# A change to a kernel

A Trainium2 kernel in Tile for eight cores. Each change is traced through the code before it is run; then its result is given, and at the end why.

## The inputs

From the reference program:

~~~python
kernel_name = 'mk_adaln_d2_jaxref_r8_9ef1ff'
~~~

The reference program's inputs, by name, type and shape, before any split over the cores:

~~~text
L0_attn_x: bfloat16 [2, 1024, 128]
L0_attn_Wq: bfloat16 [128, 128]
L0_attn_bq: bfloat16 [128]
L0_attn_Wl: bfloat16 [128, 32]
L0_attn_bl: bfloat16 [32]
L0_attn_Wk: bfloat16 [32, 128]
L0_attn_bk: bfloat16 [128]
L0_attn_Wv: bfloat16 [32, 128]
L0_attn_bv: bfloat16 [128]
L0_attn_Wo: bfloat16 [128, 128]
L0_attn_bo: bfloat16 [128]
L0_ffn_router_w: bfloat16 [8, 128]
L0_ffn_w1_w: bfloat16 [8, 512, 128]
L0_ffn_w1_b: bfloat16 [8, 512]
L0_ffn_w2_w: bfloat16 [8, 128, 512]
L0_ffn_w2_b: bfloat16 [8, 128]
L0_ffn_wg_w: bfloat16 [8, 512, 128]
L0_ffn_wg_b: bfloat16 [8, 512]
L0_c: bfloat16 [2, 128]
L0_wmod: bfloat16 [128, 768]
L1_attn_Wq: bfloat16 [128, 128]
L1_attn_bq: bfloat16 [128]
L1_attn_Wk: bfloat16 [128, 128]
L1_attn_bk: bfloat16 [128]
L1_attn_Wv: bfloat16 [128, 128]
L1_attn_bv: bfloat16 [128]
L1_attn_Wo: bfloat16 [128, 128]
L1_attn_bo: bfloat16 [128]
L1_ffn_shared_w1: bfloat16 [512, 128]
L1_ffn_shared_w2: bfloat16 [128, 512]
L1_ffn_experts_w1: bfloat16 [8, 512, 128]
L1_ffn_experts_w2: bfloat16 [8, 128, 512]
L1_ffn_gate_w: bfloat16 [8, 128]
L1_c: bfloat16 [2, 128]
L1_wmod: bfloat16 [128, 768]
~~~

## The kernel

This version passes the check below.

~~~python
from concourse import mybir
import concourse.bass as bass
from concourse.kernels.custom_comms.mesh import tile_mesh_allgather_device
F32 = mybir.dt.float32
BF = mybir.dt.bfloat16
ACT = mybir.ActivationFunctionType
ALU = mybir.AluOpType
AX = mybir.AxisListType
GROUPS = [list(range(8))]
H = 16
SCALE = 8 ** -0.5
LIMIT = 60.0
NA = 4
I32 = mybir.dt.int32
def input_shard_spec():
    return {
        "L0_attn_x": ("core_a", None, None),
        "L0_c": ("core_a", None),
        "L1_c": ("core_a", None),
    }
def kernel(tc, ins, outs):
    nc = tc.nc
    V, S, P, T = nc.vector, nc.scalar, nc.gpsimd, nc.tensor
    out = outs[0]
    with tc.sbuf_pool(name="sb", bufs=1) as sb, \
            tc.sbuf_pool(name="wk", bufs=2) as wk, \
            tc.psum_pool(name="psc", bufs=2) as psc, \
            tc.psum_pool(name="psb", bufs=2) as psb, \
            tc.psum_pool(name="psm", bufs=2) as psm:
        EN = mybir.EngineType
        zz = sb.tile([128, 512], BF, name="zz")
        idb = sb.tile([128, 128], BF, name="idb")
        idf = sb.tile([128, 128], F32, name="idf")
        hm = sb.tile([128, H], F32, name="hm")
        hmb16 = sb.tile([128, H], BF, name="hmb16")
        ones = sb.tile([1, 512], BF, name="ones")
        epst = sb.tile([128, 1], F32, name="epst")
        vx = sb.tile([128, 8, H, 9], BF, name="vx")
        P.memset(epst[:], 1e-5)
        mh = sb.tile([128, 1], F32, name="mh")
        P.memset(mh[:], -0.5)
        P.memset(idb[:], 0.0)
        P.affine_select(out=idb[:], in_=idb[:], pattern=[[-1, 128]], compare_op=ALU.not_equal,
                        fill=1.0, base=0, channel_multiplier=1)
        P.memset(hm[:], 1.0)
        P.affine_select(out=hm[:], in_=hm[:], pattern=[[-8, H]], compare_op=ALU.is_ge,
                        fill=0.0, base=0, channel_multiplier=1)
        P.affine_select(out=hm[:], in_=hm[:], pattern=[[8, H]], compare_op=ALU.is_ge,
                        fill=0.0, base=7, channel_multiplier=-1)
        hms = sb.tile([128, H], F32, name="hms")
        P.tensor_scalar(hms[:], hm[:], SCALE, None, ALU.mult)
        def load(name, shape, eng, view=None, dst=None):
            t = dst
            if t is None:
                t = sb.tile(shape, BF, name="w_" + name)
                t = t[:]
            src = ins[name]
            if view == "col":
                src = src[:].unsqueeze(1)
            elif view == "cT":
                src = src[0:1, :].rearrange("o d -> d o")
            elif len(src.shape) == 1:
                src = src[:].unsqueeze(0)
            else:
                src = src[:, :]
            eng.dma_start(out=t, in_=src)
            return t
        SQ, AQ, PQ = nc.sync, nc.scalar, nc.gpsimd
        xk = sb.tile([128, 8, 128], BF, name="xk")
        xsrc = ins["L0_attn_x"][0].rearrange("(p t) d -> p t d", p=128)
        SQ.dma_start(out=xk[:], in_=xsrc)
        cT = [load("L0_c", [128, 1], AQ, "cT"), None]
        wmod = [load("L0_wmod", [128, 768], AQ), None]
        tc.keep_in_program_order(S.preload_act_table_set("natural_log_exp_and_others"))
        Wl0 = load("L0_attn_Wl", [128, 32], SQ)
        Wkv0 = sb.tile([32, 2, 128], BF, name="Wkv0")
        load("L0_attn_Wk", None, SQ, dst=Wkv0[:, 0, :])
        load("L0_attn_Wv", None, SQ, dst=Wkv0[:, 1, :])
        Wq0 = load("L0_attn_Wq", [128, 128], SQ)
        bq0 = load("L0_attn_bq", [128, 1], SQ, "col")
        bl0 = load("L0_attn_bl", [32, 1], SQ, "col")
        bv0 = load("L0_attn_bv", [128, 1], SQ, "col")
        Wo0 = load("L0_attn_Wo", [128, 128], SQ)
        bo0 = load("L0_attn_bo", [1, 128], SQ)
        rw0 = load("L0_ffn_router_w", [8, 128], SQ)
        cT[1] = load("L1_c", [128, 1], SQ, "cT")
        wmod[1] = load("L1_wmod", [128, 768], SQ)
        P.memset(vx[:, :, :, 8:9], 1.0)
        P.memset(idf[:], 0.0)
        P.affine_select(out=idf[:], in_=idf[:], pattern=[[-1, 128]], compare_op=ALU.not_equal,
                        fill=1.0, base=0, channel_multiplier=1)
        wgT = sb.tile([128, 1, 4096], BF, name="wgT")
        w1T = sb.tile([128, 1, 4096], BF, name="w1T")
        w2T = sb.tile([128, 4, 1024], BF, name="w2T")
        v1T = sb.tile([128, 1, 4608], BF, name="v1T")
        v2T = sb.tile([128, 4, 1152], BF, name="v2T")
        tr = SQ.dma_start_transpose
        tr(out=wgT[:], in_=ins["L0_ffn_wg_w"][:, :, :].rearrange("e f d -> (e f) d"))
        tr(out=w1T[:], in_=ins["L0_ffn_w1_w"][:, :, :].rearrange("e f d -> (e f) d"))
        tr(out=w2T[:], in_=ins["L0_ffn_w2_w"][:, :, :].rearrange("e d f -> (e d) f"))
        tr(out=v1T[:, :, 0:512], in_=ins["L1_ffn_shared_w1"][:, :])
        tr(out=v1T[:, :, 512:4608], in_=ins["L1_ffn_experts_w1"][:, :, :].rearrange("e f d -> (e f) d"))
        tr(out=v2T[:, :, 0:128], in_=ins["L1_ffn_shared_w2"][:, :])
        tr(out=v2T[:, :, 128:1152], in_=ins["L1_ffn_experts_w2"][:, :, :].rearrange("e d f -> (e d) f"))
        mods = [None, None]
        def modulation(l):
            e = sb.tile([128, 1], F32, name=f"ce{l}")
            S.activation(e[:], cT[l], ACT.Exp, scale=-1.0)
            yield
            V.tensor_scalar(e[:], e[:], 1.0, None, ALU.add)
            yield
            V.reciprocal(e[:], e[:])
            yield
            scf = sb.tile([128, 1], F32, name=f"scf{l}")
            V.tensor_tensor(scf[:], cT[l], e[:], ALU.mult)
            yield
            sc = sb.tile([128, 2], BF, name=f"sc{l}")
            V.tensor_copy(sc[:, 0:1], scf[:])
            yield
            V.tensor_tensor(sc[:, 1:2], scf[:], sc[:, 0:1], ALU.subtract)
            pm = psm.tile([128, 4, 2], F32, name="pm", tag="m")
            for i, ch in enumerate((0, 1, 3, 4)):
                T.matmul(pm[:, i, :], wmod[l][:, ch * 128:(ch + 1) * 128], sc[:], start=True, stop=True)
            yield
            mcol = sb.tile([128, 4], F32, name=f"mcol{l}")
            V.reduce_sum(mcol[:], pm[:], axis=AX.X)
            yield
            V.tensor_scalar(mcol[:].rearrange("p (a b) -> p a b", b=2)[:, :, 1], mcol[:].rearrange("p (a b) -> p a b", b=2)[:, :, 1],
                            1.0, None, ALU.add)
            mods[l] = (mcol, sc)
            yield
        def gates(l):
            mcol, sc = mods[l]
            scb = sb.tile([128, 2, 128], BF, name=f"scb{l}")
            V.tensor_copy(scb[:], sc[:].unsqueeze(2).to_broadcast([128, 2, 128]))
            pg = psm.tile([128, 2, 128], F32, name="pg", tag="m")
            for i, ch in enumerate((2, 5)):
                for j in range(2):
                    T.matmul(pg[:, i, :], scb[:, j, :], wmod[l][:, ch * 128:(ch + 1) * 128],
                             start=(j == 0), stop=(j == 1))
            gr = sb.tile([128, 2, 128], F32, name=f"gr{l}")
            V.tensor_copy(gr[:], pg[:])
            sg = sb.tile([128, 2, 128], F32, name=f"sg{l}")
            V.tensor_scalar(sg[:], gr[:], 0.0, 2.0, ALU.is_ge, ALU.mult)
            mg = sb.tile([128, 2, 128], F32, name=f"mg{l}")
            V.scalar_tensor_tensor(mg[:], gr[:], -1.0, gr[:], ALU.mult, ALU.max)
            V.tensor_scalar(mg[:], mg[:], 0.25, None, ALU.max)
            gab = sb.tile([128, 2, 128], F32, name=f"gab{l}")
            V.scalar_tensor_tensor(gab[:], sg[:], -1.0, mg[:], ALU.add, ALU.mult)
            mods[l] = (mcol, gab)
        st = sb.tile([128, 8, 6], F32, name="st0")
        mv = sb.tile([128, 8, 2], F32, name="mv0")
        r0 = sb.tile([128, 8], F32, name="r0")
        xnT = sb.tile([128, 8, 128], BF, name="xnT")
        kts = [sb.tile([128, 512], BF, name=f"kT{i}") for i in range(2)]
        xf = xnT[:].rearrange("p a b -> p (a b)")
        def warm(n):
            for _ in range(n):
                w = psc.tile([128, 512], F32, name="warm", tag="sc")
                T.matmul(w[:], zz[:, 0:128], zz[:], start=True, stop=True)
        nb = sb.tile([128, 8], F32, name="nb0")
        def stats(h):
            for i in range(h * 4, h * 4 + 4):
                V.bn_stats(st[:, i, :], xk[:, i, :])
                yield
            for i in range(h * 4, h * 4 + 4):
                V.bn_aggr(mv[:, i, :], st[:, i, :])
            sl = slice(h * 4, h * 4 + 4)
            S.activation(r0[:, sl], mv[:, sl, 1], ACT.Ln, bias=epst[:])
            S.activation(r0[:, sl], r0[:, sl], ACT.Exp, scale=-0.5)
            yield
        def normed(i, eng):
            xn = wk.tile([128, 128], BF, name="xn", bufs=8)
            if eng is S:
                S.activation(xn[:], xk[:, i, :], ACT.Identity, scale=r0[:, i:i + 1], bias=nb[:, i:i + 1])
            else:
                eng.tensor_scalar(xn[:], xk[:, i, :], mv[:, i, 0:1], r0[:, i:i + 1], ALU.subtract, ALU.mult)
            return xn
        region = tc.manual_schedule(engines={EN.PE, EN.DVE, EN.Activation})
        with region:
            V.memset(zz[:], 0.0)
            warm(6)
            pidp = nc.tensor.partition_id()
            own = nc.tensor.snap((pidp % 4) * 256)
            pidv = nc.vector.partition_id()
            V.memset(ones[:], 1.0)
            V.tensor_copy(hmb16[:], hm[:])
            warm(2)
            m0 = modulation(0)
            s0 = stats(0)
            for _ in range(5):
                next(m0)
                next(s0)
            next(m0)
            pwl = psm.tile([32, 128], BF, name="pwl", tag="m")
            T.transpose(pwl[:], Wl0, idb[:])
            warm(2)
            wlT = sb.tile([32, 128], BF, name="wlT")
            wkv = sb.tile([128, 2, 128], BF, name="wkv")
            wq = sb.tile([128, 128], BF, name="wq")
            s1 = stats(1)
            next(s1)
            next(s1)
            next(s1)
            V.scalar_tensor_tensor(nb[:, 0:4], mv[:, 0:4, 0], -1.0, r0[:, 0:4], ALU.mult, ALU.mult)
            xns = [normed(0, P), normed(1, V), normed(2, S), normed(3, S)]
            V.tensor_copy(wlT[:], pwl[:])
            next(s1)
            next(s1)
            next(m0)
            next(m0)
            pkv = psm.tile([128, 256], F32, name="pkvw", tag="m")
            T.matmul(pkv[:], wlT[:], Wkv0[:].rearrange("p a b -> p (a b)"), start=True, stop=True)
            px0 = psb.tile([128, 4, 128], BF, name="px", tag="ptx")
            for t in range(4):
                T.transpose(px0[:, t, :], xns[t][:], idb[:])
            mcol0 = mods[0][0]
            V.tensor_scalar(wkv[:].rearrange("p a b -> p (a b)"), pkv[:], mcol0[:, 1:2], None, ALU.mult)
            S.copy(xnT[:, 0:4, :], px0[:])
            V.scalar_tensor_tensor(nb[:, 4:8], mv[:, 4:8, 0], -1.0, r0[:, 4:8], ALU.mult, ALU.mult)
            xns = [normed(4, V), normed(5, V), normed(6, V), normed(7, S)]
            V.tensor_scalar(wq[:], Wq0, mcol0[:, 1:2], None, ALU.mult)
            sab = sb.tile([128, 1], BF, name="sab")
            V.tensor_copy(sab[:], mcol0[:, 0:1])
            warm(1)
            pk0 = psc.tile([128, 512], F32, name="pk", tag="sc")
            T.matmul(pk0[:], wkv[:, 0, :], xf[:, 0:512], start=True, stop=True)
            pvs = [psb.tile([128, 4, H, 8], F32, name="pvv", tag="ptx")]
            for i in range(4):
                T.matmul(pvs[0][:, i].rearrange("p h d -> p (h d)"), xnT[:, i, :], wkv[:, 1, :], start=True, stop=True)
            px1 = psb.tile([128, 4, 128], BF, name="px", tag="ptx")
            for t, xn in enumerate(xns):
                T.transpose(px1[:, t, :], xn[:], idb[:])
            V.tensor_copy(kts[0][:], pk0[:])
            S.copy(xnT[:, 4:8, :], px1[:])
            pcq = psm.tile([128, 1], F32, name="pcq", tag="m")
            T.matmul(pcq[:], Wq0, sab[:], start=True, stop=True)
            cq = sb.tile([128, 1], F32, name="cq")
            V.tensor_tensor(cq[:], pcq[:], bq0, ALU.add)
            pk1 = psc.tile([128, 512], F32, name="pk", tag="sc")
            T.matmul(pk1[:], wkv[:, 0, :], xf[:, 512:1024], start=True, stop=True)
            S.copy(kts[1][:], pk1[:])
            pq = psm.tile([128, 2, 128], F32, name="pq", tag="m")
            T.matmul(pq[:].rearrange("p a b -> p (a b)"), wq[:], xf[:, bass.ds(own, 256)], start=True, stop=True)
            qT = sb.tile([128, 2, 128], BF, name="qT")
            pvs.append(psb.tile([128, 4, H, 8], F32, name="pvv", tag="ptx"))
            for i in range(4):
                T.matmul(pvs[1][:, i].rearrange("p h d -> p (h d)"), xnT[:, 4 + i, :], wkv[:, 1, :], start=True, stop=True)
            qms = {}
            def mask_q(h):
                t = sb.tile([128, 2, 128], BF, name=f"qm{h}")
                V.tensor_scalar(t[:], qT[:], hm[:, h:h + 1], None, ALU.mult)
                qms[0, h], qms[1, h] = t[:, 0, :], t[:, 1, :]
            def scores(s, h):
                sc = psc.tile([128, 8, 128], F32, name="sc", tag="sc")
                for j in range(8):
                    T.matmul(sc[:, j, :], kts[j // 4][:, (j % 4) * 128:(j % 4) * 128 + 128], qms[s, h],
                             start=True, stop=True)
                return sc
            for h in range(2):
                t = sb.tile([128, 128], BF, name=f"qa{h}")
                V.tensor_scalar(t[:], pq[:, 0, :], cq[:], hms[:, h:h + 1], ALU.add, ALU.mult)
                qms[0, h] = t[:]
            scs = [scores(0, 0), scores(0, 1)]
            S.copy(vx[:, 0:4, :, 0:8], pvs[0][:])
            V.tensor_scalar(qT[:], pq[:], cq[:], SCALE, ALU.add, ALU.mult)
            mask_q(2)
            V.tensor_copy(vx[:, 4:8, :, 0:8], pvs[1][:])
            for h in range(3, 5):
                mask_q(h)
            def masks():
                for h in range(5, H):
                    mask_q(h)
                    if h > 5 or h % 2:
                        yield
                for h in range(2):
                    t = sb.tile([128, 128], BF, name=f"qb{h}")
                    V.tensor_scalar(t[:], qT[:, 1, :], hm[:, h:h + 1], None, ALU.mult)
                    qms[1, h] = t[:]
                yield
            w2b = load("L0_ffn_w2_b", [8, 128], PQ)
            Wq1 = load("L1_attn_Wq", [128, 128], PQ)
            Wk1 = load("L1_attn_Wk", [128, 128], PQ)
            Wv1 = load("L1_attn_Wv", [128, 128], PQ)
            Wo1 = load("L1_attn_Wo", [128, 128], PQ)
            bq1 = load("L1_attn_bq", [1, 128], PQ)
            bk1 = load("L1_attn_bk", [1, 128], PQ)
            bv1 = load("L1_attn_bv", [1, 128], PQ)
            bo1 = load("L1_attn_bo", [1, 128], PQ)
            rw1 = load("L1_ffn_gate_w", [8, 128], PQ)
            bgr = sb.tile([128, 128], BF, name="bgr")
            P.memset(bgr[:], 0.0)
            PQ.dma_start(out=bgr[0:32, :], in_=ins["L0_ffn_wg_b"][:, :].rearrange("e (c f) -> (e c) f", f=128))
            b1r = sb.tile([128, 128], BF, name="b1r")
            P.memset(b1r[:], 0.0)
            PQ.dma_start(out=b1r[0:32, :], in_=ins["L0_ffn_w1_b"][:, :].rearrange("e (c f) -> (e c) f", f=128))
            x1 = [sb.tile([128, 128], F32, name=f"x1{i}") for i in range(2)]
            h2f = [sb.tile([128, 128], F32, name=f"h2f{i}") for i in range(2)]
            h2a = sb.tile([128, 128], BF, name="h2a")
            h2b = sb.tile([128, 2, 128], BF, name="h2b")
            gate0 = [sb.tile([128, 8], F32, name=f"gate0{i}") for i in range(2)]
            oTs = [sb.tile([128, 128], BF, name=f"oT{i}") for i in range(2)]
            on = sb.tile([128, 2, H, 8], BF, name="on")
            flag = sb.tile([1, 1], I32, name="flag")
            late = {}
            def mod_T(x, mcol, ca, hf, s, early=False):
                st = wk.tile([128, 6], F32, name="mst")
                mv = wk.tile([128, 2], F32, name="mmv")
                V.bn_stats(st[:], x)
                V.bn_aggr(mv[:], st[:])
                r = wk.tile([128, 1], F32, name="mr")
                V.tensor_scalar(r[:], mv[:, 1:2], 1e-5, None, ALU.add)
                P.tensor_tensor(r[:], r[:], mh[:], ALU.pow)
                yield
                xn = wk.tile([128, 128], F32, name="mxn")
                V.tensor_scalar(xn[:], x, mv[:, 0:1], r[:], ALU.subtract, ALU.mult)
                yield
                p = psm.tile([128, 128], F32, name="pmt", tag="m")
                T.transpose(p[:], xn[:], idf[:])
                if not early:
                    S.activation(h2b[:, s, :], p[:], ACT.Identity, scale=mcol[:, ca + 1:ca + 2], bias=mcol[:, ca:ca + 1])
                V.tensor_scalar(hf, p[:], mcol[:, ca + 1:ca + 2], mcol[:, ca:ca + 1], ALU.mult, ALU.add)
                if early:
                    P.tensor_copy(h2a[:], hf)
                    P.tensor_copy(h2b[:, s, :], hf)
                yield
            def route(hf, rTt, gate, renorm, early=False):
                p = psm.tile([128, 8], F32, name="pr", tag="m")
                T.matmul(p[:], hf, rTt[:], start=True, stop=True)
                lg = wk.tile([128, 8], F32, name="lg")
                V.tensor_copy(lg[:], p[:])
                m8 = wk.tile([128, 8], F32, name="m8")
                V.max(m8[:], lg[:])
                ex = wk.tile([128, 8], F32, name="ex")
                sm = wk.tile([128, 1], F32, name="sm")
                V.tensor_scalar(ex[:], lg[:], m8[:, 0:1], None, ALU.subtract)
                yield
                if early:
                    S.activation(ex[:], ex[:], ACT.Exp)
                    yield
                else:
                    th = wk.tile([128, 8], F32, name="th")
                    S.activation(th[:], ex[:], ACT.Tanh, scale=0.5)
                    yield
                    V.tensor_scalar(ex[:], th[:], -1.0, 1.0, ALU.mult, ALU.add)
                    V.reciprocal(ex[:], ex[:])
                    V.scalar_tensor_tensor(ex[:], th[:], 1.0, ex[:], ALU.add, ALU.mult)
                mk = wk.tile([128, 8], F32, name="mk")
                V.scalar_tensor_tensor(mk[:], lg[:], m8[:, 1:2], ex[:], ALU.is_ge, ALU.mult)
                V.reduce_sum(sm[:], (mk if renorm else ex)[:], axis=AX.X)
                V.reciprocal(sm[:], sm[:])
                V.tensor_scalar(gate, mk[:], sm[:], None, ALU.mult)
            def normalise(po, s):
                rl = wk.tile([128, H], F32, name="rl")
                V.reciprocal(rl[:], po[:, :, 8])
                V.tensor_tensor(on[:, s], po[:, :, 0:8], rl[:].unsqueeze(2).to_broadcast([128, H, 8]), ALU.mult)
            def attn_out(s, early=False):
                pt2 = psm.tile([128, 128], BF, name="pot", tag="m")
                T.transpose(pt2[:], on[:, s].rearrange("p h d -> p (h d)"), idb[:])
                oT = oTs[s]
                V.tensor_copy(oT[:], pt2[:])
                yield
                pw = psm.tile([128, 128], F32, name="pw", tag="m")
                T.matmul(pw[:], oT[:], late["Wog0"][:], start=True, stop=False)
                T.matmul(pw[:], ones[:, 0:128], late["bog0"][:], start=False, stop=True)
                V.tensor_tensor(x1[s][:], pw[:], xk[:, bass.ds((pidv % 4) * 2 + s, 1), :].rearrange("p o d -> p (o d)"), ALU.add)
                yield from mod_T(x1[s][:], mcol0, 2, h2f[s][:], s, early)
                yield from route(h2f[s][:], late["rT0"], gate0[s][:], False, early)
            def rT(rw, nm):
                p = psm.tile([128, 8], BF, name="prt", tag="m")
                T.transpose(p[:], rw, idb[0:8, 0:8])
                t = sb.tile([128, 8], F32, name=nm)
                V.tensor_copy(t[:], p[:])
                return t
            def scale_w2():
                gb = sb.tile([128, 128], BF, name="gb16")
                V.tensor_copy(gb[:], mods[0][1][:, 1, :])
                for c in range(4):
                    for a in range(0, 1024, 512):
                        w = w2T[:, c, a:a + 512].rearrange("p (e d) -> p e d", d=128)
                        V.tensor_tensor(w, w, gb[:].unsqueeze(1).to_broadcast([128, 4, 128]), ALU.mult)
                        yield
            def side():
                yield
                gates(0)
                gab = mods[0][1]
                late["Wog0"] = wg = sb.tile([128, 128], BF, name="wog0")
                V.tensor_tensor(wg[:], Wo0, gab[:, 0, :], ALU.mult)
                sq = sb.tile([128, 1280], BF, name="sq")
                P.tensor_tensor(sq[:, 0:256], qT[:].rearrange("p a b -> p (a b)"), qT[:].rearrange("p a b -> p (a b)"), ALU.mult)
                for i in range(2):
                    P.tensor_tensor(sq[:, 256 + i * 512:768 + i * 512], kts[i][:], kts[i][:], ALU.mult)
                yield
                p = psm.tile([32, 1], F32, name="plat", tag="m")
                T.matmul(p[:], Wl0, sab[:], start=True, stop=True)
                lat0 = sb.tile([32, 1], BF, name="lat0")
                V.tensor_tensor(lat0[:], p[:], bl0, ALU.add)
                yield
                yield
                p = psm.tile([128, 1], F32, name="pcv", tag="m")
                T.matmul(p[:], Wkv0[:, 1, :], lat0[:], start=True, stop=True)
                cv = sb.tile([128, 1], BF, name="cv")
                V.tensor_tensor(cv[:], p[:], bv0, ALU.add)
                yield
                p = psm.tile([1, 128], F32, name="pcb", tag="m")
                T.matmul(p[:], cv[:], Wo0, start=True, stop=True)
                br = sb.tile([1, 128], F32, name="br")
                V.tensor_tensor(br[:], p[:], bo0, ALU.add)
                late["bog0"] = bg = sb.tile([1, 128], BF, name="bog0")
                V.tensor_tensor(bg[:], br[:], gab[0:1, 0, :], ALU.mult)
                yield
                mx = sb.tile([H, 3], F32, name="mx")
                for i, (a, n) in enumerate(((0, 256), (256, 512), (768, 512))):
                    p = psm.tile([H, n], F32, name="pb", tag="m")
                    T.matmul(p[:], hmb16[:], sq[:, a:a + n], start=True, stop=True)
                    V.reduce_max(mx[:, i:i + 1], p[:], axis=AX.X)
                    yield
                V.tensor_tensor(mx[:, 1:2], mx[:, 1:2], mx[:, 2:3], ALU.max)
                V.tensor_tensor(mx[:, 0:1], mx[:, 0:1], mx[:, 1:2], ALU.mult)
                yield
                p = psm.tile([1, H], F32, name="pbt", tag="m")
                T.transpose(p[:], mx[:, 0:1], idf[0:H, 0:H])
                b1 = sb.tile([1, 1], F32, name="bnd")
                V.reduce_max(b1[:], p[:], axis=AX.X)
                V.tensor_scalar(flag[:], b1[:], LIMIT * LIMIT, None, ALU.is_lt)
                m1 = modulation(1)
                for _ in range(5):
                    next(m1)
                yield
                [*m1]
                yield
                gates(1)
                gab = mods[1][1]
                late["Wog1"] = wg = sb.tile([128, 128], BF, name="wog1")
                V.tensor_tensor(wg[:], Wo1, gab[:, 0, :], ALU.mult)
                late["bog1"] = bg = sb.tile([1, 128], BF, name="bog1")
                V.tensor_tensor(bg[:], bo1, gab[0:1, 0, :], ALU.mult)
                yield
                late["rT0"] = rT(rw0, "rT0")
                w2bg = sb.tile([8, 128], BF, name="w2bg")
                late["w2bg"] = w2bg
                V.tensor_tensor(w2bg[:], w2b, mods[0][1][0:8, 1, :], ALU.mult)
                yield
                late["rT1"] = rT(rw1, "rT1")
                yield
                late["bcol"] = bcol = sb.tile([128, 2, 32], F32, name="bcol")
                for i, t in enumerate((bgr, b1r)):
                    p = psm.tile([128, 32], BF, name="pbc", tag="m")
                    T.transpose(p[:], t[0:32, :], idb[0:32, 0:32])
                    V.tensor_copy(bcol[:, i, :], p[:])
                    yield
            def chain_a():
                yield
                yield
                for _ in attn_out(0, True):
                    yield
                    yield
            units = [(e, 0, 0) for e in range(NA)] + [(e, 1, 0) for e in range(NA)]
            units += [(e, 2, c) for e in range(NA, 8) for c in (0, 2)]
            gls, pls, hhs = {}, {}, {}
            def gl_bias(i):
                return units[i][1] < 2 or units[i][2] == 0
            def pl_bias(i):
                return i < NA
            def up(i, alloc=True):
                e, k, c = units[i]
                n = 256 if k == 2 else 128
                h2 = h2a[:] if k == 0 else h2b[:, 1, :] if k == 1 else h2b[:].rearrange("p a b -> p (a b)")
                m = 512 // n
                def mm(dst, w, b, c, m, bias):
                    if bias:
                        T.matmul(dst, b[:], idb[:, e * 4 + c:e * 4 + c + m].unsqueeze(2).to_broadcast([128, m, n]),
                                 start=True, stop=False)
                    for q in range(m):
                        f0 = e * 512 + (c + q) * 128
                        T.matmul(dst[:, q * n:q * n + n], w[:, 0, f0:f0 + 128], h2, start=not bias,
                                 stop=not bias or q == m - 1)
                if alloc:
                    gls[i] = psb.tile([128, 512], F32, name="pgl", tag="ptx")
                    pls[i] = pls[i - 1] if c else psc.tile([128, 1024], F32, name="pl", tag="sc")
                mm(gls[i][:], wgT, bgr, c, m, gl_bias(i))
                if c == 0:
                    mm(pls[i][:, 0:4 * n], w1T, b1r, 0, 4, pl_bias(i))
            groups = [(s, h) for s in range(2) for h in range(H)]
            pos = []
            extra = [masks(), side()]
            for g, (s, h) in enumerate(groups):
                if h == 0:
                    po = psb.tile([128, H, 9], F32, name="po", tag="ptx")
                    pos.append(po)
                pt = wk.tile([128, 8, 128], BF, name="pt", bufs=3)
                S.activation(pt[:], scs[g][:], ACT.Exp)
                if g + 2 < 32:
                    scs.append(scores(*groups[g + 2]))
                elif g == 30:
                    up(0)
                for j in range(8):
                    T.matmul(po[:, h, :], pt[:, j, :], vx[:, j, h, :], start=(j == 0), stop=(j == 7))
                if h == H - 1:
                    normalise(po, s)
                    if s == 0:
                        extra.append(chain_a())
                        extra.append(scale_w2())
                for x in list(extra):
                    next(x, None)
                if g == 22:
                    safe = nc.values_load(flag[0:1, 0:1], min_val=0, max_val=1)
        with tc.If(safe == 0):
            vxf = vx[:].rearrange("p j h d -> p j (h d)")
            onf = on[:].rearrange("p s h d -> p (s h d)")
            sc = pls[0]
            po = psm.tile([128, 9], F32, name="pof", tag="m")
            pp = psm.tile([128, 8, 128], BF, name="ppf", tag="m")
            for s in range(2):
                with tc.For_i(0, H) as h:
                    qh = wk.tile([128, 128], BF, name="qh")
                    V.tensor_scalar(qh[:], qT[:, s, :], hm[:, bass.ds(h, 1)], None, ALU.mult)
                    for j in range(2):
                        T.matmul(sc[:, j * 512:j * 512 + 512], qh[:], kts[j][:], start=True, stop=True)
                    m = wk.tile([128, 1], F32, name="fm_")
                    V.reduce_max(m[:], sc[:], axis=AX.X)
                    V.tensor_scalar(m[:], m[:], -1.0, None, ALU.mult)
                    pe = wk.tile([128, 8, 128], BF, name="pt", bufs=3)
                    S.activation(pe[:].rearrange("p a b -> p (a b)"), sc[:], ACT.Exp, bias=m[:])
                    for j in range(8):
                        T.transpose(pp[:, j, :], pe[:, j, :], idb[:])
                    pt = wk.tile([128, 8, 128], BF, name="pt", bufs=3)
                    V.tensor_copy(pt[:], pp[:])
                    for j in range(8):
                        T.matmul(po[:, 0:9], pt[:, j, :], vxf[:, j, bass.ds(h * 9, 9)], start=(j == 0), stop=(j == 7))
                    rf = wk.tile([128, 1], F32, name="rf")
                    V.reciprocal(rf[:], po[:, 8:9])
                    V.tensor_scalar(onf[:, bass.ds(h * 8 + s * 128, 8)], po[:, 0:8], rf[:], None, ALU.mult)
            for _ in attn_out(0, True):
                pass
            up(0, False)
        Wog1, bog1, rT1, bcol = late["Wog1"], late["bog1"], late["rT1"], late["bcol"]
        gT = [sb.tile([8, 128], BF, name=f"gT{i}") for i in range(2)]
        acc = [sb.tile([128, 128], F32, name=f"acc{i}") for i in range(2)]
        accp = [sb.tile([128, 128], F32, name=f"accp{i}") for i in range(2)]
        def bias2():
            for s in range(2):
                p = psm.tile([8, 128], F32, name="pgt", tag="m")
                T.transpose(p[:], gate0[s][:], idf[:])
                V.tensor_copy(gT[s][:], p[:])
                yield
            for s in range(2):
                p = psm.tile([128, 128], F32, name="pb2", tag="m")
                T.matmul(p[:], gT[s][:], late["w2bg"][:], start=True, stop=True)
                V.tensor_tensor(acc[s][:], p[:], x1[s][:], ALU.add)
                yield
        def down(i):
            e, k, c = units[i]
            if k == 2 and c == 0:
                return
            for s in (0, 1) if k == 2 else (k,):
                o = s * 128 if k == 2 else 0
                p = psm.tile([128, 128], F32, name="peo", tag="m")
                for q in range(4):
                    T.matmul(p[:], hhs[i][:, q, o:o + 128], w2T[:, q, e * 128:(e + 1) * 128],
                             start=(q == 0), stop=(q == 3))
                g = gate0[s][:, e:e + 1]
                if e >= 6:
                    V.scalar_tensor_tensor(acc[s][:], p[:], g, acc[s][:], ALU.mult, ALU.add)
                elif e == 0:
                    S.activation(accp[s][:], p[:], ACT.Copy, scale=g)
                else:
                    t = wk.tile([128, 128], F32, name="dn", bufs=4)
                    S.activation(t[:], p[:], ACT.Copy, scale=g)
                    P.tensor_tensor(accp[s][:], accp[s][:], t[:], ALU.add)
        mcol1, gab1 = mods[1]
        with tc.manual_schedule(engines={EN.PE, EN.DVE, EN.Activation, EN.Pool}):
            chain_b = attn_out(1)
            bias = bias2()
            next(chain_b)
            up(1)
            hooks = {(0, 0): chain_b, (0, 1): chain_b, (2, 0): chain_b, (3, 1): chain_b, (4, 1): chain_b, (5, 0): chain_b,
                     (6, 1): bias, (7, 1): bias, (8, 1): bias, (9, 1): bias}
            def hook(i, j):
                if (i, j) in hooks:
                    next(hooks[i, j], None)
            for i, (e, k, c) in enumerate(units):
                y = wk.tile([128, 512], BF, name="y", bufs=3)
                n = 256 if k == 2 else 128
                if gl_bias(i):
                    S.activation(y[:], gls[i][:], ACT.Gelu)
                else:
                    for q in range(2):
                        b = e * 4 + c + q
                        S.activation(y[:, q * n:q * n + n], gls[i][:, q * n:q * n + n], ACT.Gelu, bias=bcol[:, 0, b:b + 1])
                hook(i, 0)
                hhs[i] = hhs[i - 1] if c else wk.tile([128, 4, n], BF, name=f"hh{n}", bufs=4)
                if pl_bias(i):
                    V.tensor_tensor(hhs[i][:].rearrange("p a b -> p (a b)"), pls[i][:, 0:512], y[:], ALU.mult)
                else:
                    for q in range(512 // n):
                        b = e * 4 + c + q
                        V.scalar_tensor_tensor(hhs[i][:, c + q, :], pls[i][:, (c + q) * n:(c + q) * n + n],
                                               bcol[:, 1, b:b + 1], y[:, q * n:q * n + n], ALU.add, ALU.mult)
                hook(i, 1)
                if i > 1:
                    down(i - 2)
                if i + 2 < len(units):
                    up(i + 2)
            for i in (2, 1):
                down(len(units) - i)
        tc.keep_in_program_order(S.preload_act_table_set("natural_log_exp_and_others"))
        x2 = sb.tile([128, 2, 128], F32, name="x2")
        for s in range(2):
            V.tensor_tensor(x2[:, s, :], acc[s][:], accp[s][:], ALU.add)
        def norm2(x, nm):
            st = sb.tile([128, 2, 6], F32, name=nm + "st")
            mv = sb.tile([128, 2, 2], F32, name=nm + "mv")
            r = sb.tile([128, 2], F32, name=nm + "r")
            xn = sb.tile([128, 2, 128], F32, name=nm + "xn")
            for s in range(2):
                V.bn_stats(st[:, s, :], x[:, s, :])
            for s in range(2):
                V.bn_aggr(mv[:, s, :], st[:, s, :])
            V.tensor_scalar(r[:], mv[:, :, 1], 1e-5, None, ALU.add)
            P.tensor_tensor(r[:], r[:], mh[:].to_broadcast([128, 2]), ALU.pow)
            for s in range(2):
                V.tensor_scalar(xn[:, s, :], x[:, s, :], mv[:, s, 0:1], r[:, s:s + 1], ALU.subtract, ALU.mult)
            return xn
        with tc.manual_schedule(engines={EN.PE}):
            h3b = sb.tile([128, 2, 128], BF, name="h3b")
            xn = norm2(x2, "n3")
            p = psb.tile([128, 2, 128], F32, name="pt3", tag="ptx")
            warm(4)
            for s in range(2):
                T.transpose(p[:, s, :], xn[:, s, :], idf[:])
            S.activation(h3b[:, 0, :], p[:, 0, :], ACT.Identity, scale=mcol1[:, 1:2], bias=mcol1[:, 0:1])
            V.tensor_scalar(h3b[:, 1, :], p[:, 1, :], mcol1[:, 1:2], mcol1[:, 0:1], ALU.mult, ALU.add)
            warm(2)
            pk1 = psm.tile([128, 2, 128], F32, name="pk1", tag="m")
            pv1 = psm.tile([128, 2, 128], F32, name="pv1", tag="m")
            for s in range(2):
                T.matmul(pk1[:, s, :], ones[:, 0:128], bk1, start=True, stop=False)
                T.matmul(pk1[:, s, :], h3b[:, s, :], Wk1, start=False, stop=True)
            for s in range(2):
                T.matmul(pv1[:, s, :], ones[:, 0:128], bv1, start=True, stop=False)
                T.matmul(pv1[:, s, :], h3b[:, s, :], Wv1, start=False, stop=True)
            kf = sb.tile([128, 2, 128], BF, name="kf")
            v1 = sb.tile([128, 2, 129], BF, name="v1")
            P.memset(v1[:], 1.0)
            def feat(dst, p):
                t = wk.tile([128, 256], F32, name="fm")
                u = wk.tile([128, 256], F32, name="fu")
                S.activation(t[:], p, ACT.Exp)
                V.tensor_scalar(u[:], p, 0.0, None, ALU.max)
                V.scalar_tensor_tensor(dst, t[:], 1.0, u[:], ALU.min, ALU.add)
            def flat(t):
                return t[:].rearrange("p a b -> p (a b)")
            feat(flat(kf), flat(pk1))
            S.copy(v1[:, :, 0:128], pv1[:])
            pq1 = psb.tile([128, 256], F32, name="pq1", tag="ptx")
            T.matmul(pq1[:], bq1, ones[:, 0:256], start=True, stop=False)
            T.matmul(pq1[:], Wq1, flat(h3b), start=False, stop=True)
            warm(2)
            pkv = psm.tile([128, 129], F32, name="pkv", tag="m")
            for s in range(2):
                T.matmul(pkv[:], kf[:, s, :], v1[:, s, :], start=(s == 0), stop=(s == 1))
            bd = sb.tile([128, H, 8], F32, name="bd")
            hmb = hm[:].unsqueeze(2).to_broadcast([128, H, 8])
            V.tensor_tensor(bd[:], pkv[:, 0:128].rearrange("p (h m) -> p h m", h=H), hmb, ALU.mult)
            pay = sb.tile([128, 9], F32, name="pay")
            V.tensor_copy(pay[:, 8:9], pkv[:, 128:129])
            V.reduce_sum(pay[:, 0:8], bd[:].rearrange("p h m -> p m h"), axis=AX.X)
            qf = sb.tile([128, 256], BF, name="qf")
            feat(qf[:], pq1[:])
        evr = sb.tile([128, 8, 9], F32, name="evr")
        tile_mesh_allgather_device(tc, evr[:], pay[:], "R p f -> S p R f", replica_groups=GROUPS)
        tc.keep_in_program_order(S.preload_act_table_set("silu_and_others"))
        with tc.manual_schedule(engines={EN.PE}):
            kvs = sb.tile([128, 9], F32, name="kvs")
            V.reduce_sum(kvs[:], evr[:, bass.ds((pidv // 4) * 4, 4), :].rearrange("p r f -> p f r"), axis=AX.X)
            kvb = sb.tile([128, 144], BF, name="kvb")
            V.tensor_tensor(kvb[:, 0:128].rearrange("p (h m) -> p h m", h=H),
                            kvs[:, 0:8].unsqueeze(1).to_broadcast([128, H, 8]), hmb, ALU.mult)
            V.tensor_scalar(kvb[:, 128:144], hm[:], kvs[:, 8:9], None, ALU.mult)
            pnd = psb.tile([128, 2, 144], F32, name="pnd", tag="ptx")
            warm(6)
            for s in range(2):
                T.matmul(pnd[:, s, :], qf[:, s * 128:(s + 1) * 128], kvb[:], start=True, stop=True)
            rd = sb.tile([128, 2, H], F32, name="rd")
            V.tensor_scalar(rd[:], pnd[:, :, 128:144], 1e-6, None, ALU.max)
            V.reciprocal(rd[:], rd[:])
            on1 = sb.tile([128, 2, H, 8], BF, name="on1")
            oT1 = sb.tile([128, 2, 128], BF, name="oT1")
            for s in range(2):
                V.tensor_tensor(on1[:, s], pnd[:, s, 0:128].rearrange("p (h m) -> p h m", h=H),
                                rd[:, s].unsqueeze(2).to_broadcast([128, H, 8]), ALU.mult)
            p = psm.tile([128, 2, 128], BF, name="pot1", tag="m")
            warm(2)
            for s in range(2):
                T.transpose(p[:, s, :], on1[:, s].rearrange("p h d -> p (h d)"), idb[:])
            V.tensor_copy(oT1[:], p[:])
            x3 = sb.tile([128, 2, 128], F32, name="x3")
            h4f = sb.tile([128, 2, 128], F32, name="h4f")
            h4b = sb.tile([128, 2, 128], BF, name="h4b")
            gate1 = sb.tile([128, 2, 8], F32, name="gate1")
            p = psm.tile([128, 2, 128], F32, name="pw1", tag="m")
            for s in range(2):
                T.matmul(p[:, s, :], ones[:, 0:128], bog1[:], start=True, stop=False)
                T.matmul(p[:, s, :], oT1[:, s, :], Wog1[:], start=False, stop=True)
            V.tensor_tensor(x3[:], p[:], x2[:], ALU.add)
            xn = norm2(x3, "n4")
            p = psb.tile([128, 2, 128], F32, name="pt4", tag="ptx")
            warm(6)
            for s in range(2):
                T.transpose(p[:, s, :], xn[:, s, :], idf[:])
            S.activation(h4b[:, 0, :], p[:, 0, :], ACT.Identity, scale=mcol1[:, 3:4], bias=mcol1[:, 2:3])
            V.tensor_scalar(flat(h4f), flat(p), mcol1[:, 3:4], mcol1[:, 2:3], ALU.mult, ALU.add)
            S.activation(h4b[:, 1, :], p[:, 1, :], ACT.Identity, scale=mcol1[:, 3:4], bias=mcol1[:, 2:3])
            warm(1)
            pairs = [(0, 1), (2, 3), (4, 5), (6, 7), (8,)]
            work = [(s, pr) for s in range(2) for pr in pairs]
            acc1 = sb.tile([128, 2, 128], F32, name="acc1")
            yb = sb.tile([128, 2, 128], BF, name="yb")
            def up(s, pr):
                ph = psc.tile([128, len(pr), 4, 128], F32, name="ph", tag="sc")
                for i, e in enumerate(pr):
                    for c in range(4):
                        f0 = e * 512 + c * 128
                        T.matmul(ph[:, i, c, :], v1T[:, 0, f0:f0 + 128], h4b[:, s, :], start=True, stop=True)
                hs = wk.tile([128, len(pr), 4, 128], BF, name="hs", bufs=3)
                S.activation(hs[:], ph[:], ACT.Silu)
                return hs
            def down1(s, pr, hs):
                for i, e in enumerate(pr):
                    p = psm.tile([128, 128], F32, name="peo1", tag="m")
                    for c in range(4):
                        T.matmul(p[:], hs[:, i, c, :], v2T[:, c, e * 128:(e + 1) * 128],
                                 start=(c == 0), stop=(c == 3))
                    if e == 0:
                        V.tensor_copy(acc1[:, s, :], p[:])
                    else:
                        V.scalar_tensor_tensor(acc1[:, s, :], p[:], gate1[:, s, e - 1:e], acc1[:, s, :],
                                               ALU.mult, ALU.add)
                    if e == 8:
                        V.tensor_tensor(acc1[:, s, :], acc1[:, s, :], gab1[:, 1, :], ALU.mult)
                        V.tensor_tensor(yb[:, s, :], acc1[:, s, :], x3[:, s, :], ALU.add)
            hss = [up(*work[0])]
            for s in range(2):
                with tc.high_priority():
                    [*route(h4f[:, s, :], rT1, gate1[:, s, :], True)]
            for i, w in enumerate(work):
                if i + 1 < len(work):
                    hss.append(up(*work[i + 1]))
                down1(*w, hss[i])
        every = sb.tile([128, 2, 8, 128], BF, name="every")
        ov = out[:, :, :].rearrange("b (p q s) d -> p b q s d", q=4, p=128)
        for s in range(2):
            tile_mesh_allgather_device(tc, every[:, s], yb[:, s, :], "R p f -> S p R f", replica_groups=GROUPS)
        for s in range(2):
            for b in range(2):
                nc.sync.dma_start(out=ov[:, b, :, s, :], in_=every[:, s, b * 4:b * 4 + 4, :])
~~~

## The check

Each version is built for the chip and then run in the instruction-level simulator with its race detector on. The run must end, and the outputs must be finite and agree with the reference within bounds. A version can fail by a data race, a semaphore race, a deadlock, NaN or inf, wrong values, a read of memory that it has not written, or a refusal by the build. The simulator fills memory that was never written with NaN and refuses most reads of bytes that still belong to an earlier tile. Tile gives a tile its slot at its first write; tiles of one tag take their slots in the order in which the code first writes them, while other ready work may be reordered; a deadlock over slots is found when the kernel is built.

## Change 1, to the kernel above

~~~diff
--- before.py
+++ after.py
@@ -318,7 +318,9 @@
                 p = psm.tile([128, 128], F32, name="pmt", tag="m")
                 T.transpose(p[:], xn[:], idf[:])
                 if not early:
+                    yield
                     S.activation(h2b[:, s, :], p[:], ACT.Identity, scale=mcol[:, ca + 1:ca + 2], bias=mcol[:, ca:ca + 1])
+                    yield
                 V.tensor_scalar(hf, p[:], mcol[:, ca + 1:ca + 2], mcol[:, ca:ca + 1], ALU.mult, ALU.add)
                 if early:
                     P.tensor_copy(h2a[:], hf)
@@ -574,7 +576,8 @@
             bias = bias2()
             next(chain_b)
             up(1)
-            hooks = {(0, 0): chain_b, (0, 1): chain_b, (2, 0): chain_b, (3, 1): chain_b, (4, 1): chain_b, (5, 0): chain_b,
+            hooks = {(0, 1): chain_b, (1, 1): chain_b, (2, 0): chain_b, (3, 0): chain_b, (3, 1): chain_b, (4, 1): chain_b,
+                     (5, 0): chain_b, (5, 1): chain_b,
                      (6, 1): bias, (7, 1): bias, (8, 1): bias, (9, 1): bias}
             def hook(i, j):
                 if (i, j) in hooks:
~~~

### Trace

1. What the diff alters, in its order.
 - Hunk 1 (`mod_T`): for `early=False`, one `yield` before the `S.activation` that writes `h2b[:, s, :]` from `p` (psm tag "m"), and one after it, before the Vector write of `hf`.
 - Hunk 2 (`hooks`): `chain_b` is advanced at (0,1), (1,1), (2,0), (3,0), (3,1), (4,1), (5,0), (5,1). Before it was (0,0), (0,1), (2,0), (3,1), (4,1), (5,0). The bias entries are unchanged. Shapes, tags and semaphores are not named anew.

2. The yields of `attn_out(1)` after the change:
 - Y1: after `V.tensor_copy(oT[:], pt2[:])`.
 - Y2: after pw, x1, stats and the Pool pow.
 - Y3: after `xn`.
 - Y4: after `T.transpose(p[:], xn[:], idf[:])` (new).
 - Y5: after the `h2b` activation (new).
 - Y6: after `hf`.
 - Y7: in `route`, after the subtract into `ex`.
 - Y8: after Tanh.
 - Then the generator ends, writing `gate0[1]`.

3. Mapping onto calls. The `next(chain_b)` before the loop reaches Y1. Then (0,1) reaches Y2, (1,1) Y3, (2,0) Y4, (3,0) Y5, (3,1) Y6, (4,1) Y7, (5,0) Y8, and (5,1) the end. That is nine advances for eight yields and the end, so the chain is complete. The default in `next(hooks[i, j], None)` hides nothing.

4. Is `gate0[1]` ready for its readers? `bias2` first transposes `gate0[0]` at (6,1) and `gate0[1]` at (7,1). `down(4)` is the first with s=1, called at i=6 by `down(i - 2)`. The write is traced at (5,1), ahead of both. `x1[1]`, read by `bias2` at (9,1), is written at (0,1). Both are in order.

5. Does holding `pmt` longer exhaust tag "m", which has two slots?
 - `pmt` is first written at (2,0). `down(0)` at i=2 takes the other slot for `peo`, and its reader `S.activation(accp[s][:], ...)` follows at once.
 - Trip 3 runs (3,0), whose activation reads `pmt`, and then (3,1), whose Vector instruction is its last reader. Only then does `down(1)` take a slot.
 - No first write of tag "m" waits on a reader traced behind it, so no slot cycle forms.

6. Who reads `h2b[:, 1, :]`, and when? `units` holds indices 0 to 3 as (e,0,0), 4 to 7 as (e,1,0), and from 8 on k=2. `up` chooses `h2b[:, 1, :] if k == 1`. The loop tail is `if i + 2 < len(units): up(i + 2)`.
 - i=0: `up(2)`, k=0, reads `h2a`, written by `chain_a`.
 - i=1: `up(3)`, k=0, reads `h2a`.
 - i=2: `up(4)`, `units[4]` = (0,1,0), k=1, reads `h2b[:, 1, :]`.
 - i=3: `up(5)`, k=1, the same operand.

7. When is that half written? Trip 2 runs Gelu, `hook(2, 0)`, the multiply, `hook(2, 1)` (no entry), `down(0)` and `up(4)`. `hook(2, 0)` now stops at Y4, after the transpose and before the activation. The activation is traced at (3,0), one trip later. Previously the (2,0) advance ran transpose, `h2b` and `hf` together, so `up(4)` came after the write.

8. Could some other write cover those bytes? `h2b` is a bufs=1 tile of pool `sb`. Its writers are this activation and `P.tensor_copy(h2b[:, s, :], hf)` when `early`. That copy is reached from `chain_a` and the fallback, each as `attn_out(0, True)`, so s=0. Columns 128 to 255 of each partition have no earlier writer and no memset. The tile already holds its slot through the s=0 half, so neither allocation nor a missing tile stops the read.

9. Could scheduling put the activation first? PE and Activation are both in this `manual_schedule`, and the dependency tracking follows traced accesses. `up(4)` is traced first, so the later activation is a write after a read and must wait for those matmuls. The read is therefore ordered ahead of the write, and it is not a race. On PE the matmuls keep program order. In `up(4)`, `pl_bias(4)` is false, but the wgT group has its bias start, so four wgT matmuls and four w1T matmuls take the unwritten moving operand.

10. Weighing. The chain count, the gates and the PSUM slots hold. The certain fault is `up(4)` at i=2 reading `h2b[:, 1, :]` before its only write at hook (3,0). Those bytes still hold the NaN fill. NaN would follow through `gls[4]` into `accp[1]`, but the read of never-written memory is met first, on every schedule. The forecast is a failure by that read.

Verdict before the run: it reads memory that it has not written, or goes out of bounds (chance of passing: 3 in 100).

### Result

The version read memory that it had not written, or went out of bounds.

~~~text
concourse.bass_interp.WorkerFailure: Worker process crashed during simulation: 1 (exit code 1), 2 (exit code 1), 3 (exit code 1), 4 (exit code 1), 5 (exit code 1), 6 (exit code 1), 7 (exit code 1), 8 (exit code 1)
Worker 1 raised RuntimeError: Attempt to read data for sbuf tensor h2b_378 (id: 82) accessed memory that's uninitialized
(The other workers' errors are in this exception's `raised`, and on stderr.)
~~~

## Trying a fix

Steps 6 and 7 found this fault. "h2b_378 (id: 82)" is the tile `h2b`, whose s=1 half `up(4)` reads at i=2, one trip before the activation at (3,0). The repair must advance `chain_b` to Y5 before `up(4)`; (2,1) is free and lies there.

~~~diff
--- before.py
+++ after.py
@@ -577,5 +577,5 @@
             next(chain_b)
             up(1)
-            hooks = {(0, 1): chain_b, (1, 1): chain_b, (2, 0): chain_b, (3, 0): chain_b, (3, 1): chain_b, (4, 1): chain_b,
+            hooks = {(0, 1): chain_b, (1, 1): chain_b, (2, 0): chain_b, (2, 1): chain_b, (3, 1): chain_b, (4, 1): chain_b,
                      (5, 0): chain_b, (5, 1): chain_b,
                      (6, 1): bias, (7, 1): bias, (8, 1): bias, (9, 1): bias}
~~~

With (2,1) in place of (3,0), the activation is traced before `up(4)`, and both new yields stay. There are still nine advances, so `gate0[1]` is complete at (5,1), before `bias2` and `down(4)`. `pmt` stays live across `down(0)`, which uses the other slot of tag "m"; its last reader at (3,1) precedes `down(1)`. The remaining risk is a second fault in the shifted order, which the crash could have hidden; none shows in the code. Chance of passing: 94 in 100.

The patched version passed the check.

The run confirms that `up(4)` now finds `h2b[:, 1, :]` written and that no second fault was hidden; the patched version was not run on a chip. The patch cures the fault: it moves the write ahead of its reader, and both new `yield` lines stay. It gives up the change's hook at (3,0), so the activation no longer sits a trip after the transpose. Dropping the first new `yield` would also put the activation ahead, at (2,0).

## Why change 1 failed

The deciding rule is that dependencies follow the traced order of accesses: a read traced before the only write gets no dependency on it, and the write waits for the read. Before the change, one advance at (2,0) ran the transpose, the activation and `hf` together, ahead of the `up(i + 2)` that ends the trip; that order of tracing was the protection.

A chip would be harmed too (not run): expert 0 for s=1 would be computed from leftover bytes, wrong values reaching `accp[1]`.

The trace in hindsight. The forecast of the trace was right, by the true cause; steps 6 and 7 decided it. The result settles the doubt in step 8, whether another write covers that half: none does. The slot argument of step 5 is borne out: a deadlock over slots is found when the kernel is built, and this version was built and reached the simulator. The patched version passed with the same count of advances, which agrees with steps 3 and 4. No step rested on left-out lines; the trace named no second fault, and the run showed none.

To carry over. When a change adds a `yield` to a generator or moves the hooks that advance it, list for each advance the writes it now reaches, and compare them with the first reader between two hooks, here `up(i + 2)` at the end of a trip.
